# A change to a kernel

A Trainium2 kernel in raw Bass. Each change is traced through the code before it is run; then its result is given, and at the end why.

## The inputs

From the reference program:

~~~python
kernel_name = 'mk_gnn_resnorm_d2_gnn_r8_f3c02a'
~~~

The reference program's inputs, by name, type and shape:

~~~text
x: float32 [1250, 768]
src: int32 [40000]
dst: int32 [40000]
edge_type_3: int32 [40000]
node_type_3: int32 [1250]
L0_gnn_W_fc: float32 [64, 64]
L0_gnn_attn_l: float32 [12, 64]
L0_gnn_attn_r: float32 [12, 64]
L0_gnn_W_res: float32 [64, 64]
L1_gnn_node_emb: float32 [3, 128]
L1_gnn_w_rel1: float32 [3, 896, 896]
L1_gnn_w_root1: float32 [896, 896]
L1_gnn_b1: float32 [896]
L1_gnn_w_rel2: float32 [3, 896, 768]
L1_gnn_w_root2: float32 [896, 768]
L1_gnn_b2: float32 [768]
L1_gnn_w_rel3: float32 [3, 768, 768]
L1_gnn_w_root3: float32 [768, 768]
L1_gnn_b3: float32 [768]
~~~

## The kernel

This version passes the check below. Parts that the changes do not touch are left out, as marked.

~~~python
from contextlib import ExitStack
import concourse.bass as bass
from concourse import mybir
ALU = mybir.AluOpType
ACT = mybir.ActivationFunctionType
AX = mybir.AxisListType
F32 = mybir.dt.float32
F32R = mybir.dt.float32r
BF16 = mybir.dt.bfloat16
FP16 = mybir.dt.float16
I32 = mybir.dt.int32
U16 = mybir.dt.uint16
N = 1250
T = 125
NT = N // T
E = 40000
CH = 125
NCH = E // CH
CG = 4
# ... lines 20 to 22 left out
EJ = NCH // EQ
R = 3
# ... lines 25 to 27 left out
KEY = R * WD
BANK = NT // 2
MAGIC = 12582912.0
EXACT = 4096.0
H = 12
HD = 64
D = H * HD
KX = D // 128
D1 = D + 128
SLOPE = 0.2
EPS = 1e-5
# ... lines 39 to 41 left out
def count_matrices(nc, io, dram, csum, nbr, score_cols, ident):
    with ExitStack() as ctx:
        sb = lambda name, shape, dt: ctx.enter_context(nc.sbuf_tensor(name, shape, dt))
        ps = lambda name, shape, dt: ctx.enter_context(nc.psum_tensor(name, shape, dt))
        sem = lambda name: ctx.enter_context(nc.semaphore(name))
# ... lines 47 to 68 left out
        stage = sb("ct_stage", [T + 1, 2, R, NT, T], F32)
# ... lines 70 to 79 left out
        res = sb("res_tile", [T, 2, D // 2], F32)
        rows = sb("score_rows", [2 * H, T], F32)
# ... lines 82 to 93 left out
        half = sem("csum_half"); summed = sem("summed"); turned_c = sem("turned_c"); tp_free = sem("tp_free")
# ... lines 95 to 105 left out
        block = ctx.enter_context(nc.Block())
        @block.sync
        def _(sp):
# ... lines 109 to 151 left out
        def _(pool):
            nc.gpsimd.memset(u[:], 0.0).then_inc(cleared, 1)
            nc.gpsimd.memset(wresT[:], 0.0).then_inc(cleared, 1)
            nc.gpsimd.iota(iota_rem[:], [[1, T], [0, REM_B]], channel_multiplier=0, allow_small_or_imprecise_dtypes=True).then_inc(consts, 1)
            nc.gpsimd.iota(iota_key[:], [[R * N, NT], [N, R], [1, WD]], channel_multiplier=0, allow_small_or_imprecise_dtypes=True).then_inc(consts, 1)
            nc.gpsimd.iota(minus_w[:], [[-WD, NW]], channel_multiplier=0, allow_small_or_imprecise_dtypes=True).then_inc(consts, 1)
            nc.gpsimd.iota(num[:, 0], [[1, NRUN]], base=1, channel_multiplier=0, allow_small_or_imprecise_dtypes=True).then_inc(consts, 1)
            nc.gpsimd.iota(num[:, 1], [[-1, NRUN]], base=NRUN, channel_multiplier=0, allow_small_or_imprecise_dtypes=True).then_inc(consts, 1)
            nc.gpsimd.iota(wst[:], [[WD - 1, 2]], channel_multiplier=WD, allow_small_or_imprecise_dtypes=True).then_inc(consts, 1)
            nc.gpsimd.memset(oh_rem[:, T], 1.0).then_inc(consts, 1)
            nc.gpsimd.memset(nob[:], NOEDGE).then_inc(consts, 1)
            nc.gpsimd.memset(zero[:], 0.0).then_inc(consts, 1)
            with pool.Fori(0, NT // 2) as tt:
                for b in range(2):
                    tile_staged(pool, tt, b)
                    g = tt * 2 + b
                    pool.wait_ge(csum_kept, g)
                    pool.wait_ge(turned_c, g)
                    nc.gpsimd.tensor_tensor(csf[:], stage[0:T, b, 0], stage[0:T, b, 1], ALU.add).then_inc(half, 1)
                    pool.wait_ge(half, g + 1)
                    nc.gpsimd.tensor_tensor(csf[:], csf[:], stage[0:T, b, 2], ALU.add).then_inc(summed, 1)
        @block.vector
        def _(dve):
# ... lines 175 to 199 left out
            for b in range(2):
                q = slice(b * HD, (b + 1) * HD)
                uq = u[q].rearrange("p k c -> p (k c)")
                for m in range(2):
                    at = m * H + b
# ... lines 205 to 262 left out
        def _(act):
# ... lines 264 to 268 left out
            def keep_products(g):
                act.wait_ge(proj_done, g + 1)
                act.wait_ge(proj_out, g * 32)
                at = score_cols[:, :, bass.ds(g, 1), :]
# ... lines 273 to 312 left out
        def _(pe):
            pe.wait_ge(keyed, 2)
            for m, ed in enumerate((rem[:], key[:])):
                for q in range(EQ):
                    ins = nc.tensor.transpose(tp[0:CH, m, q * EJ:(q + 1) * EJ], ed[:, q], ident[0:EJ, 0:EJ])
# ... lines 318 to 320 left out
            nc.tensor.transpose(sc[:, 1, 0:HD], wres2[:].rearrange("e b d -> e (b d)"),
                                ident[0:HD, 0:HD]).then_inc(small_turned, 1)
# ... lines 323 to 334 left out
            def window(tt, w):
                p = w % 2
                wi = tt * (2 * WT) + w
                lo, hi = run_range(pe, wi)
# ... lines 339 to 341 left out
                with pe.Fori(lo, hi) as q:
                    n = pe.snap(items)
                    for b in range(CG):
                        pe.wait_ge(oh_ready[b], n + 1)
                        for m in range(2):
                            ins = nc.tensor.matmul(win[:, p, m, 0:BANK * KEY], oh_rem[:, :, bass.ds(q * CG + b, 1)].rearrange("e s c -> e (s c)"),
                                                   oh_key[:, b, m * BANK * KEY:(m + 1) * BANK * KEY],
                                                   start=False, stop=False, skip_group_check=True)
                        ins.then_inc(oh_used[b], 1)
                    pe.reg_add(items, items, 1)
                zeros_onto(p, 1, False).then_inc(win_full[p], 1)
            def turn_x(g):
                pe.wait_ge(x_in, g * 16 + 16)
                if not (isinstance(g, int) and g == 0):
                    pe.wait_ge(tp_free, g * 3 - 3)
                for k in range(KX):
                    ins = nc.tensor.transpose(tp[:, k // 3, (k % 3) * T:(k % 3 + 1) * T],
                                              xs[:, k * 128:(k + 1) * 128], ident[0:T, 0:T])
                ins.then_inc(xt_turned, 1)
            def products(g):
# ... lines 362 to 368 left out
                for k in range(KX):
                    ins = nc.tensor.matmul(sc[0:2 * H, 1, 0:T], u[:, k], xT[:, k // 3, k % 3],
                                           start=k == 0, stop=k == KX - 1)
                ins.then_inc(proj_done, 1)
            def turn_sum(tt, b, last=False):
# ... lines 374 to 377 left out
                for s in range(NT):
                    ins = nc.tensor.transpose(tp[0:T, s // 4, (s % 4) * T:(s % 4 + 1) * T], csf[:, s],
                                              ident[0:T, 0:T])
                ins.then_inc(turned_c, 1)
# ... lines 382 to 390 left out
            with pe.Fori(0, NT // 2 - 1) as tt:
# ... lines 392 to 398 left out
def identity(nc, ident):
    with nc.semaphore("id_zero") as id_zero, nc.semaphore("id_done") as id_done, nc.Block() as block:
        @block.gpsimd
        def _(pool):
            nc.gpsimd.memset(ident[:], 0.0).then_inc(id_zero, 1)
# ... lines 404 to 410 stand in the diff
        a1 = sb("a1_all", [T, 2, N], F32)
# ... lines 412 to 418 stand in the diff
        block = ctx.enter_context(nc.Block())
        @block.sync
        def _(sp):
            sp.dma_start(rows[:, 0], dram["scores"][1]).then_inc(a2_in, 16)
            for h in range(H):
                if h >= 2:
# ... lines 425 to 440 stand in the diff
                    nc.vector.tensor_tensor_reduce(junk[:, t % 2], a1[:, h % 2], nbr[:, t], 1.0, -3e38,
                                                   ALU.subtract, ALU.max, tops[:, t, h:h + 1]).then_inc(maxed, 1)
            dve.wait_ge(turned, 1)
            for m, k in enumerate((4, 4, 2)):
                nc.vector.tensor_copy(rows[:, 1, m * 4 * T:(m * 4 + k) * T], pm[0:H, m, 0:k * T]).then_inc(dv, 1)
            dve.wait_ge(dv, 3)
            dve.wait_ge(a2_in, 16)
            nc.vector.tensor_tensor(rows[:, 2], rows[:, 0], rows[:, 1], ALU.add).then_inc(dv, 1)
            dve.wait_ge(dv, 4)
            nc.vector.scalar_tensor_tensor(out=rows[:, 1], in0=rows[:, 2], scalar=SLOPE, in1=rows[:, 2],
                                           op0=ALU.mult, op1=ALU.max).then_inc(dv, 1)
            dve.wait_ge(dv, 5)
            nc.vector.tensor_tensor(rows[:, 2], rows[:, 0], rows[:, 1], ALU.subtract)
            nc.vector.scalar_tensor_tensor(out=rows[:, 3], in0=rows[:, 0], scalar=SLOPE, in1=rows[:, 1],
# ... lines 455 to 460 stand in the diff
            ins.then_inc(turned, 1)
def attention_sum(nc, io, dram, x, res, score_cols, csum, ident):
    with ExitStack() as ctx:
        sb = lambda name, shape, dt: ctx.enter_context(nc.sbuf_tensor(name, shape, dt))
        ps = lambda name, shape, dt: ctx.enter_context(nc.psum_tensor(name, shape, dt))
        sem = lambda name: ctx.enter_context(nc.semaphore(name))
        uv = sb("uv", [T, 2, 2, N], F32)
        ex = sb("ex", [T, 2, 2, N], F32)
        pw = sb("pw", [T, 2, N], F32)
        xh = sb("xh", [T, 2, NT, HD + 1], F32)
        oT = sb("oT", [HD + 1, N], F32)
# ... lines 472 to 484 left out
        block = ctx.enter_context(nc.Block())
        @block.sync
        def _(sp):
            sp.dma_start(wfc[:], io["L0_gnn_W_fc"]).then_inc(w_in, 16)
            with sp.Fori(0, H // 2) as hh:
                for b in range(2):
                    sp.wait_ge(uv_used[b], hh)
                    for m in range(2):
                        sp.dma_start(uv[:, b, m], dram["uv"][m, bass.ds(hh * 2 + b, 1), :].to_broadcast([T, N])
                                     ).then_inc(uv_in[b], 16)
        @block.gpsimd
        def _(pool):
            nc.gpsimd.memset(wfcT[:], 0.0).then_inc(w_clear, 1)
            nc.gpsimd.memset(xh[:], 1.0).then_inc(w_clear, 1)
            pool.wait_ge(w_clear, 2)
            with pool.Fori(0, H // 2) as hh:
                for b in range(2):
                    pool.wait_ge(o_full[b], hh)
                    nc.gpsimd.tensor_copy(xh[:, b, :, 0:HD], x[:, :, bass.ds((hh * 2 + b) * HD, HD)]
                                          ).then_inc(xh_ready[b], 1)
        @block.scalar
        def _(act):
            def keep_sum(hh, b):
                act.wait_ge(o_full[b], hh + 1)
                act.wait_ge(f_full, hh * 2 + b)
                for c, (o, w) in enumerate(ROWS):
                    nc.scalar.copy(oT[:, o:o + w], po[:, b, c, 0:w]).then_inc(o_kept, 1)
            def head(hh, b, before=None):
                act.wait_ge(uv_in[b], hh * 32 + 32)
                for s in range(NT):
                    if s == 2 and before:
                        keep_sum(*before)
                    act.wait_ge(p_ready, (hh * 2 + b) * NT + s - (s > 0 or b > 0))
                    for m in range(2):
                        ins = nc.scalar.activation(ex[:, s % 2, m], uv[:, b, m], ACT.Exp,
                                                   bias=score_cols[:, m, s, bass.ds(hh * 2 + b, 1)])
                        ins.then_inc(e_ready, 1)
                nc.scalar.drain().then_inc(uv_used[b], 1)
            run_heads(act, head, keep_sum)
        @block.vector
        def _(dve):
# ... lines 526 to 529 left out
            def divide(hh, b):
# ... lines 531 to 535 left out
                nc.vector.reciprocal(rden[:], den[:]).then_inc(dn, 1)
                dve.wait_ge(dn, g * 2 + 2)
                for t in range(NT):
                    at = res[:, t, bass.ds(g * HD, HD)]
                    nc.vector.scalar_tensor_tensor(out=at, in0=sums[:, t // 5, t % 5, 0:HD],
                                                   scalar=rden[:, t // 5, t % 5:t % 5 + 1], in1=at,
                                                   op0=ALU.mult, op1=ALU.add).then_inc(f_used, 1)
            def head(hh, b, before=None):
                for s in range(NT):
# ... lines 545 to 551 left out
                    nc.vector.scalar_tensor_tensor(out=pw[:, s % 2], in0=ex[:, s % 2, 0], scalar=CAP, in1=csum[:, s, :],
                                                   op0=ALU.min, op1=ALU.mult).then_inc(p_ready, 1)
            run_heads(dve, head, divide)
        @block.tensor
        def _(pe):
            pe.wait_ge(w_in, 16)
            nc.tensor.transpose(pf[0:HD, 0, 0:HD], wfc[:], ident[0:HD, 0:HD]).then_inc(w_turned, 1)
            pe.wait_ge(w_kept, 2)
            def turn(hh, b):
                g = hh * 2 + b
                pe.wait_ge(o_kept, g * 3 + 3)
                pe.wait_ge(f_used, g * NT)
                for t in range(NT):
                    ins = nc.tensor.matmul(pf[:, t // 5, (t % 5) * (HD + 1):(t % 5 + 1) * (HD + 1)],
                                           oT[:, t * T:(t + 1) * T], wfcT[:], start=True, stop=True)
                ins.then_inc(f_full, 1)
            def head(hh, b, before=None):
                pe.wait_ge(xh_ready[b], hh + 1)
                for s in range(NT):
                    if s == 4 and before:
                        turn(*before)
                    pe.wait_ge(p_ready, (hh * 2 + b) * NT + s + 1)
                    for c, (o, w) in enumerate(ROWS):
                        ins = nc.tensor.matmul(po[:, b, c, 0:w], xh[:, b, s, :], pw[:, s % 2, o:o + w],
                                               start=s == 0, stop=s == NT - 1)
                    ins.then_inc(p_used, 1)
                pe.drain().then_inc(o_full[b], 1)
            run_heads(pe, head, turn)
def run_heads(eng, head, after):
    head(0, 0)
    with eng.Fori(0, H // 2 - 1) as hh:
        head(hh, 1, (hh, 0))
# ... lines 584 to 700 stand in the diff
        self.typed = n == 0
        self.KT = din // 128
        self.S = NG * self.KT
        self.fills = [(self.KT + 1) // 2, self.KT // 2]
        self.before = before
        self.steps = before.steps + (R + 1) * before.S if before else 0
# ... lines 707 to 723 stand in the diff
        ct_in = [sem(f"ct_in{b}") for b in range(3)]
# ... lines 725 to 730 stand in the diff
            def load(L, q, src, k):
                sp.wait_ge(w_lo_done, L.weights + q * L.KT + k - (k > 0))
                sp.dma_start(w_raw[:, k % 2, 0:L.dout], src).then_inc(w_in[k % 2], 16)
            for L in PLANS:
                w_root, w_rel = io[f"L1_gnn_w_root{L.n + 1}"], io[f"L1_gnn_w_rel{L.n + 1}"]
                if L.before:
                    sp.wait_ge(out_done, L.before.outs + NT)
                sp.dma_start(bc[:, 0:L.dout], io[f"L1_gnn_b{L.n + 1}"].rearrange("(a n) -> a n", a=1)
                             .to_broadcast([T, L.dout])).then_inc(bias_in, 16)
                for k in range(L.KT):
                    load(L, 0, w_root[k * 128:(k + 1) * 128, :], k)
# ... lines 742 to 749 stand in the diff
                        pool.wait_ge(agg_done, L.steps + (r * NG + (3, 4, NG + 1, NG + 2, NG)[g]) * L.KT)
                        pool.dma_start(ct[:, CT_SLOT[g]].bitcast(F32),
                                       dram["ct"][bass.ds(r, 1), g].rearrange("a (s p) d -> (a p) s d", p=T)
# ... lines 753 to 763 stand in the diff
                    fill = (L.n * R + r) * CT_USES[slot] + (g // 2 if slot < 2 else 0)
                    pe.wait_ge(ct_in[slot], (fill + 1) * 16)
                f = slice(k * 128, (k + 1) * 128)
                typed = L.typed and k == L.KT - 1
                rows = R if typed else 128
                left = (lambda s: [hot[:, s]]) if typed else (lambda s: [h_hi[:, s, f], h_lo[:, s, f]])
                if r is None:
                    pairs = [(h, identr[:, j]) for j in range(2) for h in left(2 * g + j)]
                else:
                    pairs = [(h, ct[:, CT_SLOT[g], s]) for s in range(NT) for h in left(s)]
                for i, (a, b) in enumerate(pairs):
                    if not exact:
                        a, b = f32(a), f32(b)
                    ins = nc.tensor.matmul(pa[0:rows, n % 2, 0:GP], a, b, start=i == 0, stop=i == len(pairs) - 1)
                ins.then_inc(agg_done, 1)
            def product(L, q, n, r, exact):
                g, k = divmod(n, L.KT)
                typed = L.typed and k == L.KT - 1
                if g == 0 and typed:
                    b = k % 2
                    pe.wait_ge(w_in[b], (L.filled[b] + q * L.fills[b] + k // 2 + 1) * 16)
                    if r is not None:
                        pe.wait_ge(w_lo_done, L.weights + q * L.KT)
                    for c in range(2):
                        ins = nc.tensor.matmul(pw[:, c, 0:L.half], embT[:], w_raw[:, b, c * L.half:(c + 1) * L.half],
                                               start=True, stop=True)
                    ins.then_inc(emb_w, 1)
# ... lines 791 to 806 stand in the diff
            def sweep(L, q, r=None, exact=True):
                aggregate(L, q, 0, r, exact)
                for n in range(L.S):
                    if n + 1 < L.S:
                        aggregate(L, q, n + 1, r, exact)
                    product(L, q, n, r, exact)
            big = pe.alloc_register("big_counts")
            pe.reg_load(big, many[0:1, 0:1])
            for L in PLANS:
                sweep(L, 0)
                with pe.Fori(0, R) as r:
                    with pe.If_eq(big, 0):
                        sweep(L, r + 1, r)
                    with pe.Else():
# ... lines 821 to 834 stand in the diff
                        b = k % 2
                        if root and L.before:
                            P = L.before
                            act.wait_ge(prod_done, L.steps - P.KT + min(k, P.KT - 1) + 1)
                        if not root:
                            act.wait_ge(prod_done, L.steps + (q * NG - 1) * L.KT + k + 1)
                        if L.typed and k == L.KT - 1:
                            act.wait_ge(emb_w, q + 1)
                            nc.scalar.copy(w_hi[0:R, k, 0:L.dout].rearrange("p (c n) -> p c n", c=2),
                                           pw[:, :, 0:L.half]).then_inc(w_hi_done, 1)
# ... lines 845 to 871 stand in the diff
                    t = 2 * g + j
                    at = acc[:, t, 0:L.dout].rearrange("p (c n) -> p c n", c=2)
# ... lines 874 to 887 stand in the diff
                        dve.wait_ge(w_hi_done, L.weights + q * L.KT + k + 1)
                        if L.typed and k == L.KT - 1:
                            halves = lambda ap: ap.rearrange("p (c n) -> p c n", c=2)
                            nc.vector.tensor_tensor(halves(w_lo[0:R, k, 0:L.dout]), pw[:, :, 0:L.half],
                                                    halves(w_hi[0:R, k, 0:L.dout].bitcast(F32)),
                                                    ALU.subtract).then_inc(w_lo_done, 1)
# ... lines 894 to 903 stand in the diff
                                            g_hi[0:rows, n % 3].bitcast(F32), ALU.subtract).then_inc(lo_done, 1)
                    if k == 0 and g > 0:
                        output(L, q, g - 1, r)
# ... lines 907 to 954 stand in the diff
def kernel(**inputs):
    import numpy as np
    import concourse.bacc as bacc
    from concourse.bass_utils import run_bass_kernel_spmd
    nc = bacc.Bacc("TRN2", target_bir_lowering=False, num_devices=1)
    arrays = {f"in_{n}_dram": np.ascontiguousarray(inputs[n]) for n in _INS}
    io = {n: nc.dram_tensor(f"in_{n}_dram", arrays[f"in_{n}_dram"].shape,
                            mybir.dt.from_np(arrays[f"in_{n}_dram"].dtype), kind="ExternalInput").ap() for n in _INS}
    out = nc.dram_tensor("out_0_dram", (N, D), F32, kind="ExternalOutput").ap()
    build(nc, io, out)
    return run_bass_kernel_spmd(nc, [arrays], core_ids=[0]).results[0]["out_0_dram"]
~~~

## The check

Each version is built for the chip and then run in the instruction-level simulator with its race detector on. The run must end, and the outputs must be finite and agree with the reference within bounds. A version can fail by a data race, a semaphore race, a deadlock, NaN or inf, wrong values, a read of memory that it has not written, or a refusal by the build. The simulator fills memory that was never written with NaN and refuses most reads of bytes that still belong to an earlier tile. The race detector takes semaphore waits and drains, with what follows from them, as order. Queue order serves between TensorE's matmuls and transposes, except in the row-tile case below; on another engine it does not order a compute instruction's write after an earlier compute instruction's read, whatever the distance. It also counts as data races, when nothing orders them, two engines on one PSUM bank and 32-partition quadrant, reads included; two matmuls from different row tiles of one tiling mode into one bank and quadrant; and two Pool instructions in which different Q7 cores both read or both write the same 16 partitions, the cores being counted from each operand's start partition. A wait on an engine's compute instruction covers its earlier compute instructions. Most reads of SBUF or PSUM bytes last written under another tensor's name are refused, padding included.

## Change 1, to the kernel above

~~~diff
--- before.py
+++ after.py
@@ -404,7 +404,8 @@
             pool.wait_ge(id_zero, 1)
             nc.gpsimd.affine_select(out=ident[:], in_=ident[:], compare_op=ALU.not_equal, fill=1.0, base=0,
                                     pattern=[[-1, 128]], channel_multiplier=1).then_inc(id_done, 1)
-def attention_maxima(nc, io, dram, x, res, nbr, ident):
+def attention_maxima(nc, io, dram, x, res, nbr, node, ident):
+    identr, inv, hot, embT, many = node
     with ExitStack() as ctx:
         sb = lambda name, shape, dt: ctx.enter_context(nc.sbuf_tensor(name, shape, dt))
         sem = lambda name: ctx.enter_context(nc.semaphore(name))
@@ -412,7 +413,18 @@
         junk = sb("junk", [T, 2, N], F32)
         tops = sb("tops", [T, NT, H], F32)
         rows = sb("rows_b2", [H, 4, N], F32)
+        nt = sb("nt", [T, NT], I32)
+        ntf = sb("ntf", [T, NT], F32)
+        kind = sb("kind", [T, NT, R], F32)
+        emb = sb("emb", [R, 128], F32)
+        part = sb("deg_part", [NT * R, NT, T], F32)
+        deg = sb("deg", [NT * R, T], F32)
+        top_col = sb("top_col", [T, 1], F32)
+        top = sb("top", [1, 1], F32)
         pm = ctx.enter_context(nc.psum_tensor("pm", [128, 3, 512], F32))
+        pd = ctx.enter_context(nc.psum_tensor("pdeg", [128, 512], F32))
+        small_in = sem("small_in"); kinds = sem("kinds"); dc = sem("dv_c0"); deg_sum = sem("deg_sum")
+        deg_turned = sem("deg_turned"); most_in = sem("most_in")
         a1_in = [sem(f"a1_in{b}") for b in range(2)]
         maxed = sem("maxed"); x_in = sem("x_in_b2")
         a2_in = sem("a2_in"); turned = sem("tops_turned"); dv = sem("dv_b2"); uv_out = sem("uv_out")
@@ -425,16 +437,45 @@
                     sp.wait_ge(maxed, (h - 1) * NT)
                 sp.dma_start(a1[:, h % 2], dram["scores"][0, h:h + 1, :].to_broadcast([T, N])).then_inc(a1_in[h % 2], 16)
                 if h == 1:
+                    with nc.allow_non_contiguous_dma(reason="1250 numbers"):
+                        sp.dma_start(nt[:], io["node_type_3"].rearrange("(t p) -> p t", p=T)).then_inc(small_in, 16)
+                    sp.dma_start(emb[:], io["L1_gnn_node_emb"]).then_inc(small_in, 16)
+                    sp.dma_start(part[:], dram["deg"].rearrange("t (r s d) -> (t r) s d", r=R, s=NT)).then_inc(small_in, 16)
                     sp.dma_start(x, io["x"].rearrange("(t p) f -> p t f", p=T)).then_inc(x_in, 16)
-                    sp.dma_start(res[:], dram["res"].rearrange("(t p) f -> p t f", p=T)).then_inc(x_in, 16)
+                    sp.dma_start(res, dram["res"].rearrange("(t p) f -> p t f", p=T)).then_inc(x_in, 16)
             sp.wait_ge(x_in, 32)
             sp.wait_ge(dv, 6)
             sp.dma_start(dram["uv"].rearrange("m h n -> h m n"), rows[:, 2:4]).then_inc(uv_out, 16)
             sp.wait_ge(uv_out, 16)
+        @block.gpsimd
+        def _(pool):
+            nc.gpsimd.iota(kind[:], [[0, NT], [1, R]], channel_multiplier=0, allow_small_or_imprecise_dtypes=True).then_inc(kinds, 1)
+        def node_tables(dve):
+            dve.wait_ge(small_in, 48)
+            dve.wait_ge(kinds, 1)
+            nc.vector.tensor_copy(ntf[:], nt[:]).then_inc(dc, 1)
+            dve.wait_ge(dc, 1)
+            nc.vector.tensor_tensor(hot[:], kind[:], ntf[:, :, None].to_broadcast([T, NT, R]), ALU.is_equal)
+            nc.vector.tensor_reduce(deg[:], part[:].rearrange("q s d -> q d s"), AX.X, ALU.add).then_inc(deg_sum, 1)
+            for j in range(2):
+                nc.vector.tensor_copy(identr[:, j, j * T:(j + 1) * T], ident[0:T, 0:T])
+                nc.vector.tensor_scalar(identr[:, j, (1 - j) * T:(2 - j) * T], ident[0:T, 0:T], 0.0, None, ALU.mult)
+            dve.wait_ge(deg_turned, 1)
+            nc.vector.tensor_copy(embT[:], pd[:, 64:64 + R])
+            nc.vector.tensor_scalar(inv[:], pd[0:T, 0:NT * R], 1.0, None, ALU.max).then_inc(dc, 1)
+            nc.vector.tensor_reduce(top_col[:], pd[0:T, 0:NT * R], AX.X, ALU.max).then_inc(most_in, 1)
+            dve.wait_ge(dc, 2)
+            nc.vector.reciprocal(inv[:], inv[:])
+            dve.wait_ge(deg_turned, 2)
+            nc.vector.tensor_reduce(top[:], pd[0:1, 128:128 + T], AX.X, ALU.max).then_inc(dc, 1)
+            dve.wait_ge(dc, 3)
+            nc.vector.tensor_scalar(many[:], top[:], EXACT, None, ALU.is_gt)
         @block.vector
         def _(dve):
             for h in range(H):
                 dve.wait_ge(a1_in[h % 2], (h // 2 + 1) * 16)
+                if h == 1:
+                    node_tables(dve)
                 for t in range(NT):
                     if h or t >= 2:
                         dve.wait_ge(maxed, h * NT + t - 1)
@@ -455,6 +496,12 @@
                                            op0=ALU.mult, op1=ALU.subtract).then_inc(dv, 1)
         @block.tensor
         def _(pe):
+            pe.wait_ge(small_in, 48)
+            nc.tensor.transpose(pd[:, 64:64 + R], emb[:], ident[0:R, 0:R])
+            pe.wait_ge(deg_sum, 1)
+            nc.tensor.transpose(pd[0:T, 0:NT * R], deg[:], ident[0:NT * R, 0:NT * R]).then_inc(deg_turned, 1)
+            pe.wait_ge(most_in, 1)
+            nc.tensor.transpose(pd[0:1, 128:128 + T], top_col[:], ident[0:T, 0:T]).then_inc(deg_turned, 1)
             pe.wait_ge(maxed, H * NT)
             for t in range(NT):
                 ins = nc.tensor.transpose(pm[0:H, t // 4, (t % 4) * T:(t % 4 + 1) * T], tops[:, t, :], ident[0:T, 0:T])
@@ -584,117 +631,10 @@
         head(hh + 1, 0, (hh, 1))
     head(H // 2 - 1, 1, (H // 2 - 1, 0))
     after(H // 2 - 1, 1)
-def norm_tiles(nc, x, res, dram, name):
-    with ExitStack() as ctx:
-        sb = lambda n, shape, dt: ctx.enter_context(nc.sbuf_tensor(n + name, shape, dt))
-        sem = lambda n: ctx.enter_context(nc.semaphore(n + name))
-        st = sb("st", [T, NT, 2, 6], F32)
-        mv = sb("mv", [T, NT, 2], F32)
-        ve = sb("ve", [T, 3, NT], F32)
-        added = sem("ln_added"); stats = sem("ln_stats"); aggr = sem("ln_aggr"); ve_s = sem("ln_ve")
-        rooted = sem("ln_rooted"); normed = sem("ln_normed"); out_s = sem("ln_out")
-        block = ctx.enter_context(nc.Block())
-        @block.vector
-        def _(dve):
-            for t in range(NT):
-                nc.vector.scalar_tensor_tensor(out=x[:, t], in0=res[:, t, 0:D], scalar=0.0, in1=x[:, t],
-                                               op0=ALU.max, op1=ALU.add).then_inc(added, 1)
-            for t in range(NT):
-                dve.wait_ge(added, t + 1)
-                for m in range(2):
-                    nc.vector.bn_stats(st[:, t, m], x[:, t, m * 384:(m + 1) * 384]).then_inc(stats, 1)
-            for t in range(NT):
-                dve.wait_ge(stats, 2 * t + 2)
-                nc.vector.bn_aggr(mv[:, t], st[:, t]).then_inc(aggr, 1)
-            dve.wait_ge(aggr, NT)
-            nc.vector.tensor_scalar(ve[:, 0], mv[:, :, 1], EPS, None, ALU.add).then_inc(ve_s, 1)
-            dve.wait_ge(rooted, 1)
-            nc.vector.reciprocal(ve[:, 2], ve[:, 1]).then_inc(ve_s, 1)
-            dve.wait_ge(ve_s, 2)
-            for t in range(NT):
-                nc.vector.tensor_scalar(x[:, t], x[:, t], mv[:, t, 0:1], ve[:, 2, t:t + 1], ALU.subtract,
-                                        ALU.mult).then_inc(normed, 1)
-        @block.scalar
-        def _(act):
-            act.wait_ge(ve_s, 1)
-            nc.scalar.activation(ve[:, 1], ve[:, 0], ACT.Sqrt).then_inc(rooted, 1)
-        @block.sync
-        def _(sp):
-            for t in range(NT):
-                sp.wait_ge(normed, t + 1)
-                sp.dma_start(dram[t * T:(t + 1) * T, :], x[:, t]).then_inc(out_s, 16)
-            sp.wait_ge(out_s, 16 * NT)
 GP = 2 * T
 NG = N // GP
 CT_SLOT = [0, 1, 0, 1, 2]
 CT_USES = [2, 2, 1]
-def node_state(nc, io, dram, h_hi, h_lo, acc, hot, embT, identr, inv, many, ident):
-    with ExitStack() as ctx:
-        sb = lambda name, shape, dt: ctx.enter_context(nc.sbuf_tensor(name, shape, dt))
-        sem = lambda name: ctx.enter_context(nc.semaphore(name))
-        nt = sb("nt", [T, NT], I32)
-        ntf = sb("ntf", [T, NT], F32)
-        kind = sb("kind", [T, NT, R], F32)
-        emb = sb("emb", [R, 128], F32)
-        part = sb("deg_part", [NT * R, NT, T], F32)
-        deg = sb("deg", [NT * R, T], F32)
-        top_col = sb("top_col", [T, 1], F32)
-        top = sb("top", [1, 1], F32)
-        pd = ctx.enter_context(nc.psum_tensor("pdeg", [128, 512], F32))
-        small_in = sem("small_in"); x_in = [sem(f"x1_in{b}") for b in range(2)]; kinds = sem("kinds")
-        dv = sem("dv_c0"); deg_sum = sem("deg_sum"); deg_turned = sem("deg_turned"); most_in = sem("most_in")
-        hi = sem("hi_c0"); lo = sem("lo_c0")
-        block = ctx.enter_context(nc.Block())
-        @block.sync
-        def _(sp):
-            with nc.allow_non_contiguous_dma(reason="1250 numbers"):
-                sp.dma_start(nt[:], io["node_type_3"].rearrange("(t p) -> p t", p=T)).then_inc(small_in, 16)
-            sp.dma_start(emb[:], io["L1_gnn_node_emb"]).then_inc(small_in, 16)
-            sp.dma_start(part[:], dram["deg"].rearrange("t (r s d) -> (t r) s d", r=R, s=NT)).then_inc(small_in, 16)
-            for b in range(2):
-                sp.dma_start(acc[:, b * 5:b * 5 + 5, 0:D],
-                             dram["x1"][b * 5 * T:(b + 1) * 5 * T, :].rearrange("(t p) f -> p t f", p=T)).then_inc(x_in[b], 16)
-        @block.gpsimd
-        def _(pool):
-            nc.gpsimd.iota(kind[:], [[0, NT], [1, R]], channel_multiplier=0, allow_small_or_imprecise_dtypes=True).then_inc(kinds, 1)
-        @block.tensor
-        def _(pe):
-            pe.wait_ge(small_in, 48)
-            nc.tensor.transpose(pd[:, 64:64 + R], emb[:], ident[0:R, 0:R])
-            pe.wait_ge(deg_sum, 1)
-            nc.tensor.transpose(pd[0:T, 0:NT * R], deg[:], ident[0:NT * R, 0:NT * R]).then_inc(deg_turned, 1)
-            pe.wait_ge(most_in, 1)
-            nc.tensor.transpose(pd[0:1, 128:128 + T], top_col[:], ident[0:T, 0:T]).then_inc(deg_turned, 1)
-        @block.vector
-        def _(dve):
-            dve.wait_ge(small_in, 48)
-            dve.wait_ge(kinds, 1)
-            nc.vector.tensor_copy(ntf[:], nt[:]).then_inc(dv, 1)
-            dve.wait_ge(dv, 1)
-            nc.vector.tensor_tensor(hot[:], kind[:], ntf[:, :, None].to_broadcast([T, NT, R]), ALU.is_equal)
-            nc.vector.tensor_reduce(deg[:], part[:].rearrange("q s d -> q d s"), AX.X, ALU.add).then_inc(deg_sum, 1)
-            dve.wait_ge(deg_turned, 1)
-            nc.vector.tensor_copy(embT[:], pd[:, 64:64 + R])
-            nc.vector.tensor_scalar(inv[:], pd[0:T, 0:NT * R], 1.0, None, ALU.max).then_inc(dv, 1)
-            nc.vector.tensor_reduce(top_col[:], pd[0:T, 0:NT * R], AX.X, ALU.max).then_inc(most_in, 1)
-            dve.wait_ge(dv, 2)
-            nc.vector.reciprocal(inv[:], inv[:]).then_inc(dv, 1)
-            for j in range(2):
-                nc.vector.tensor_copy(identr[:, j, j * T:(j + 1) * T], ident[0:T, 0:T])
-                nc.vector.tensor_scalar(identr[:, j, (1 - j) * T:(2 - j) * T], ident[0:T, 0:T], 0.0, None, ALU.mult)
-            dve.wait_ge(deg_turned, 2)
-            nc.vector.tensor_reduce(top[:], pd[0:1, 128:128 + T], AX.X, ALU.max).then_inc(dv, 1)
-            dve.wait_ge(dv, 4)
-            nc.vector.tensor_scalar(many[:], top[:], EXACT, None, ALU.is_gt)
-            for t in range(NT):
-                dve.wait_ge(hi, t + 1)
-                nc.vector.tensor_tensor(h_lo[:, t, 0:D], acc[:, t, 0:D], h_hi[:, t, 0:D].bitcast(F32),
-                                        ALU.subtract).then_inc(lo, 1)
-        @block.scalar
-        def _(act):
-            for t in range(NT):
-                act.wait_ge(x_in[t // 5], 16)
-                nc.scalar.copy(h_hi[:, t, 0:D], acc[:, t, 0:D]).then_inc(hi, 1)
 class Plan:
     def __init__(self, n, din, dout, before=None):
         self.n, self.dout, self.half = n, dout, dout // 2
@@ -707,17 +647,22 @@
         self.weights = before.weights + (R + 1) * before.KT if before else 0
         self.filled = [before.filled[b] + (R + 1) * before.fills[b] if before else 0 for b in range(2)]
         self.outs = n * (R + 1) * NT
-        self.turned = (n - 1) * NT
+        self.turned = n * NT
 PLANS = []
 for _n, (_din, _dout) in enumerate(((D1, D1), (D1, D), (D, D))):
     PLANS.append(Plan(_n, _din, _dout, PLANS[-1] if PLANS else None))
-def rgcn_layers(nc, io, dram, bufs):
-    h_hi, h_lo, hot, embT, acc, w_hi, w_lo, w_raw, g_hi, g_lo, ct, bc, identr, inv, many = bufs
+def rgcn_layers(nc, io, dram, out, bufs):
+    f32 = lambda ap: ap.bitcast(F32)
+    h_hi, h_lo, hot, embT, acc, w_hi, w_lo, w_raw, g_hi, g_lo, ct, bc, identr, inv, many, res, back = bufs
     with ExitStack() as ctx:
         sem = lambda name: ctx.enter_context(nc.semaphore(name))
         pa = ctx.enter_context(nc.psum_tensor("pa", [128, 2, 512], F32))
-        pp = ctx.enter_context(nc.psum_tensor("pp", [T, 2, 2, 512], F32))
-        pw = ctx.enter_context(nc.psum_tensor("emb_w_sum", [R, 2, 512], F32))
+        pp = ctx.enter_context(nc.psum_tensor("pp", [T, 3, 2, 512], F32))
+        pw = pp[0:R, 2]
+        sb = lambda name, shape: ctx.enter_context(nc.sbuf_tensor(name, shape, F32))
+        st = sb("norm_stats", [T, 2, 2, 6])
+        mv = sb("norm_mean_var", [T, 2, 2])
+        ve = sb("norm_var_eps", [T, 3, 2])
         bias_in = sem("bias_in")
         w_in = [sem(f"w_raw_in{b}") for b in range(2)]
         w_hi_done = sem("w_hi_done"); w_lo_done = sem("w_lo_done"); emb_w = sem("emb_w")
@@ -725,6 +670,8 @@
         agg_done = sem("agg_done"); hi_done = sem("g_hi_done"); lo_done = sem("g_lo_done")
         prod_done = sem("prod_done"); out_done = sem("out_done")
         h_hi_done = sem("h_hi_done"); h_lo_done = sem("h_lo_done")
+        norm_dv = sem("norm_dv"); rooted = sem("norm_rooted"); normed = sem("normed"); x1_out = [sem(f"x1_out{b}") for b in range(2)]
+        back_in = sem("x1_back"); out_out = sem("out_out")
         block = ctx.enter_context(nc.Block())
         @block.sync
         def _(sp):
@@ -742,8 +689,27 @@
                 with sp.Fori(0, R) as r:
                     for k in range(L.KT):
                         load(L, r + 1, w_rel[bass.ds(r, 1), k * 128:(k + 1) * 128, :].rearrange("a p n -> (a p) n"), k)
+            sp.wait_ge(prod_done, PLANS[2].steps)
+            for b in range(2):
+                sp.wait_ge(x1_out[b], 32 * ((NG + 1 - b) // 2))
+            for g in range(NG):
+                sp.wait_ge(out_out, 32 * g)
+                for j in range(2):
+                    t = 2 * g + j
+                    sp.dma_start(back[j], dram["x1"][t * T:(t + 1) * T, :]).then_inc(back_in, 16)
+                for j in range(2):
+                    t = 2 * g + j
+                    sp.wait_ge(normed, NT + t + 1)
+                    sp.dma_start(out[t * T:(t + 1) * T, :], back[j]).then_inc(out_out, 16)
+            sp.wait_ge(out_out, 16 * NT)
         @block.gpsimd
         def _(pool):
+            for g in range(NG):
+                if g >= 2:
+                    pool.wait_ge(x1_out[g % 2], 32 * (g // 2))
+                for t in range(2 * g, 2 * g + 2):
+                    pool.wait_ge(normed, t + 1)
+                    pool.dma_start(dram["x1"][t * T:(t + 1) * T, :], acc[:, t, 0:D]).then_inc(x1_out[g % 2], 16)
             for L in PLANS:
                 with pool.Fori(0, R) as r:
                     for g in range(NG):
@@ -753,11 +719,10 @@
                                        ).then_inc(ct_in[CT_SLOT[g]], 16)
         @block.tensor
         def _(pe):
-            f32 = lambda ap: ap.bitcast(F32)
             def aggregate(L, q, n, r, exact):
                 g, k = divmod(n, L.KT)
                 pe.wait_ge(lo_done, L.steps + q * L.S + n - (n > 0))
-                if r is None and k == 0 and L.before:
+                if r is None and k == 0:
                     pe.wait_ge(h_lo_done, L.turned + 2 * g + 2)
                 if r is not None and k == 0:
                     slot = CT_SLOT[g]
@@ -791,16 +756,17 @@
                 pe.wait_ge(lo_done, L.steps + q * L.S + n + 1)
                 if g == 0:
                     pe.wait_ge(w_lo_done, L.weights + q * L.KT + k + 1)
-                if k == 0:
-                    pe.wait_ge(out_done, L.outs + (q * NG + g) * 2)
                 rows = R if typed else 128
                 parts = [(g_hi, w_hi), (g_hi, w_lo), (g_lo, w_hi)]
                 if typed and exact:
                     parts.pop()
                 for j in range(2):
+                    t = 2 * g + j
+                    if k == 0:
+                        pe.wait_ge(out_done, L.outs + q * NT + (t - 2 if t > 2 else 0))
                     for i, (gm, wm) in enumerate(parts):
                         for c in range(2):
-                            ins = nc.tensor.matmul(pp[:, j, c, 0:L.half], gm[0:rows, n % 3, j * T:(j + 1) * T],
+                            ins = nc.tensor.matmul(pp[:, t % 3, c, 0:L.half], gm[0:rows, n % 3, j * T:(j + 1) * T],
                                                    wm[0:rows, k, c * L.half:(c + 1) * L.half],
                                                    start=k == 0 and i == 0, stop=k == L.KT - 1 and i == len(parts) - 1)
                 ins.then_inc(prod_done, 1)
@@ -821,14 +787,20 @@
                         sweep(L, r + 1, r, False)
         @block.scalar
         def _(act):
+            def root_of_variance(i):
+                act.wait_ge(norm_dv, i * 10 + 9)
+                nc.scalar.activation(ve[:, 1], ve[:, 0], ACT.Sqrt).then_inc(rooted, 1)
             def turn(L, g):
                 for t in range(2 * g, 2 * g + 2):
-                    act.wait_ge(agg_done, L.steps)
-                    act.wait_ge(out_done, L.outs - NT + t + 1)
-                    nc.scalar.activation(h_hi[:, t, 0:L.before.dout], acc[:, t, 0:L.before.dout],
-                                         ACT.Relu).then_inc(h_hi_done, 1)
-            def sweep(L, q):
-                root = isinstance(q, int)
+                    if L.before:
+                        act.wait_ge(agg_done, L.steps)
+                        act.wait_ge(out_done, L.outs - NT + t + 1)
+                        nc.scalar.activation(h_hi[:, t, 0:L.before.dout], acc[:, t, 0:L.before.dout],
+                                             ACT.Relu).then_inc(h_hi_done, 1)
+                    else:
+                        act.wait_ge(normed, t + 1)
+                        nc.scalar.copy(h_hi[:, t, 0:D], acc[:, t, 0:D]).then_inc(h_hi_done, 1)
+            def sweep(L, q, root=False, final=False):
                 for n in range(L.S):
                     g, k = divmod(n, L.KT)
                     if g == 0:
@@ -845,27 +817,71 @@
                         else:
                             act.wait_ge(w_in[b], (L.filled[b] + q * L.fills[b] + k // 2 + 1) * 16)
                             nc.scalar.copy(w_hi[:, k, 0:L.dout], w_raw[:, b, 0:L.dout]).then_inc(w_hi_done, 1)
-                    if root and L.before and k == 0 and g == 0:
+                    if root and n == 0:
+                        if not L.before:
+                            root_of_variance(0)
                         turn(L, 0)
-                    if root and L.before and k == 2 and g + 1 < NG:
-                        turn(L, g + 1)
+                    if root and g + 1 < NG:
+                        if not L.before and k == 4:
+                            root_of_variance(g + 1)
+                        if k == (2 if L.before else 5):
+                            turn(L, g + 1)
+                    if final and g and k == 4:
+                        root_of_variance(NG + g - 1)
                     rows = R if L.typed and k == L.KT - 1 else 128
                     act.wait_ge(agg_done, L.steps + q * L.S + n + 1)
                     act.wait_ge(prod_done, L.steps + q * L.S + (n - 2 if n >= 3 else 0))
                     nc.scalar.copy(g_hi[0:rows, n % 3], pa[0:rows, n % 2, 0:GP]).then_inc(hi_done, 1)
             for L in PLANS:
-                sweep(L, 0)
-                with act.Fori(0, R) as r:
+                sweep(L, 0, root=True)
+                final = L is PLANS[-1]
+                with act.Fori(0, R - final) as r:
                     sweep(L, r + 1)
+                if final:
+                    sweep(L, R, final=True)
+                    root_of_variance(2 * NG - 1)
         @block.vector
         def _(dve):
+            def normalize(i, stage, tiles, more):
+                c = i * 10
+                if stage < 2:
+                    j = stage
+                    nc.vector.scalar_tensor_tensor(out=tiles[j], in0=more[j], scalar=0.0, in1=tiles[j],
+                                                   op0=ALU.max, op1=ALU.add).then_inc(norm_dv, 1)
+                    dve.wait_ge(norm_dv, c + j * 3 + 1)
+                    for m in range(2):
+                        nc.vector.bn_stats(st[:, j, m], tiles[j][:, m * 384:(m + 1) * 384]).then_inc(norm_dv, 1)
+                elif stage == 2:
+                    dve.wait_ge(norm_dv, c + 6)
+                    for j in range(2):
+                        nc.vector.bn_aggr(mv[:, j], st[:, j]).then_inc(norm_dv, 1)
+                    dve.wait_ge(norm_dv, c + 8)
+                    nc.vector.tensor_scalar(ve[:, 0], mv[:, :, 1], EPS, None, ALU.add).then_inc(norm_dv, 1)
+                else:
+                    dve.wait_ge(rooted, i + 1)
+                    nc.vector.reciprocal(ve[:, 2], ve[:, 1]).then_inc(norm_dv, 1)
+                    dve.wait_ge(norm_dv, c + 10)
+                    for j in range(2):
+                        nc.vector.tensor_scalar(tiles[j], tiles[j], mv[:, j, 0:1], ve[:, 2, j:j + 1],
+                                                ALU.subtract, ALU.mult).then_inc(normed, 1)
+            def first_norm(g, stage):
+                at = range(2 * g, 2 * g + 2)
+                normalize(g, stage, [acc[:, t, 0:D] for t in at], [res[:, t] for t in at])
+            def last_norm(g, stage):
+                if stage == 0:
+                    dve.wait_ge(back_in, 32 * (g + 1))
+                normalize(NG + g, stage, back, [acc[:, t, 0:D] for t in range(2 * g, 2 * g + 2)])
             def turn(L, g):
                 for t in range(2 * g, 2 * g + 2):
                     dve.wait_ge(h_hi_done, L.turned + t + 1)
-                    P = L.before
-                    nc.vector.scalar_tensor_tensor(out=h_lo[:, t, 0:P.dout], in0=acc[:, t, 0:P.dout], scalar=0.0,
-                                                   in1=h_hi[:, t, 0:P.dout].bitcast(F32), op0=ALU.max,
-                                                   op1=ALU.subtract).then_inc(h_lo_done, 1)
+                    if L.before:
+                        P = L.before
+                        nc.vector.scalar_tensor_tensor(out=h_lo[:, t, 0:P.dout], in0=acc[:, t, 0:P.dout], scalar=0.0,
+                                                       in1=f32(h_hi[:, t, 0:P.dout]), op0=ALU.max,
+                                                       op1=ALU.subtract).then_inc(h_lo_done, 1)
+                    else:
+                        nc.vector.tensor_tensor(h_lo[:, t, 0:D], acc[:, t, 0:D], f32(h_hi[:, t, 0:D]),
+                                                ALU.subtract).then_inc(h_lo_done, 1)
             def output(L, q, g, r):
                 dve.wait_ge(prod_done, L.steps + (q * NG + g + 1) * L.KT)
                 for j in range(2):
@@ -874,14 +890,16 @@
                     if r is None:
                         if j == 0 and g == 0:
                             dve.wait_ge(bias_in, 16 * (L.n + 1))
-                        nc.vector.tensor_tensor(at, pp[:, j, :, 0:L.half],
+                        if not L.before:
+                            dve.wait_ge(x1_out[g % 2], 32 * (g // 2 + 1))
+                        nc.vector.tensor_tensor(at, pp[:, t % 3, :, 0:L.half],
                                                 bc[:, 0:L.dout].rearrange("p (c n) -> p c n", c=2),
                                                 ALU.add).then_inc(out_done, 1)
                     else:
-                        nc.vector.scalar_tensor_tensor(out=at, in0=pp[:, j, :, 0:L.half],
+                        nc.vector.scalar_tensor_tensor(out=at, in0=pp[:, t % 3, :, 0:L.half],
                                                        scalar=inv[:, bass.ds(r + t * R, 1)],
                                                        in1=at, op0=ALU.mult, op1=ALU.add).then_inc(out_done, 1)
-            def sweep(L, q, r=None):
+            def sweep(L, q, r=None, final=False):
                 for n in range(L.S):
                     g, k = divmod(n, L.KT)
                     if g == 0:
@@ -894,10 +912,18 @@
                         else:
                             nc.vector.tensor_tensor(w_lo[:, k, 0:L.dout], w_raw[:, k % 2, 0:L.dout],
                                                     w_hi[:, k, 0:L.dout].bitcast(F32), ALU.subtract).then_inc(w_lo_done, 1)
-                    if r is None and L.before and k == 0 and g == 0:
+                    if r is None and n == 0:
+                        if not L.before:
+                            for stage in range(4):
+                                first_norm(0, stage)
                         turn(L, 0)
-                    if r is None and L.before and k == 2 and g + 1 < NG:
-                        turn(L, g + 1)
+                    if r is None and g + 1 < NG:
+                        if not L.before and 1 <= k <= 4:
+                            first_norm(g + 1, k - 1)
+                        if k == (2 if L.before else 5):
+                            turn(L, g + 1)
+                    if final and g and 1 <= k <= 4:
+                        last_norm(g - 1, k - 1)
                     rows = R if L.typed and k == L.KT - 1 else 128
                     dve.wait_ge(hi_done, L.steps + q * L.S + n + 1)
                     nc.vector.tensor_tensor(g_lo[0:rows, n % 3], pa[0:rows, n % 2, 0:GP],
@@ -907,48 +933,48 @@
                 output(L, q, NG - 1, r)
             for L in PLANS:
                 sweep(L, 0)
-                with dve.Fori(0, R) as r:
+                final = L is PLANS[-1]
+                with dve.Fori(0, R - final) as r:
                     sweep(L, r + 1, r)
-def load_rows(nc, x, dram):
-    with nc.semaphore("x_back") as x_back, nc.Block() as block:
-        @block.sync
-        def _(sp):
-            sp.dma_start(x[:], dram.rearrange("(t p) f -> p t f", p=T)).then_inc(x_back, 16)
-            sp.wait_ge(x_back, 16)
+                if final:
+                    sweep(L, R, R - 1, final=True)
+                    for stage in range(4):
+                        last_norm(NG - 1, stage)
 def build(nc, io, out):
     dram = {name: nc.dram_tensor("s_" + name, list(shape), F32, kind="Internal").ap() for name, shape in {
         "ends": (2, NCH), "ct": (R, NG, N, GP), "deg": (NT, R * NT * T), "scores": (2, H, N), "uv": (2, H, N),
         "x1": (N, D),
         "res": (N, D)}.items()}
     sb = nc.sbuf_tensor
-    with sb("ident", [128, 128], F32) as ident:
+    with ExitStack() as ctx:
+        t = lambda name, shape, dt=F32: ctx.enter_context(sb(name, shape, dt))
+        ident = t("ident", [128, 128])
         identity(nc, ident)
-        with (sb("csum", [T, NT, N], U16) as csum, sb("nbr", [T, NT, N], BF16) as nbr,
-              sb("score_cols", [T, 2, NT, H], F32) as score_cols):
-            count_matrices(nc, io, dram, csum, nbr, score_cols, ident)
-            with sb("x", [T, NT, D], F32) as x_all, sb("res", [T, NT, D], F32) as res:
-                x = x_all[:]
-                attention_maxima(nc, io, dram, x, res, nbr, ident)
-                attention_sum(nc, io, dram, x, res, score_cols, csum, ident)
-                norm_tiles(nc, x, res, dram["x1"], "_1")
-        with sb("acc", [T, NT, D1], F32) as acc:
-            with ExitStack() as ctx:
-                t = lambda name, shape, dt=F32: ctx.enter_context(nc.sbuf_tensor(name, shape, dt))
-                h_hi = t("h_hi", [T, NT, D1], F32R)
-                h_lo = t("h_lo", [T, NT, D1], F32R)
-                identr = t("identr", [T, 2, GP], F32R)
-                inv = t("inv", [T, NT * R])
-                hot = t("hot", [T, NT, R], F32R)
-                embT = t("embT", [128, R])
-                many = t("many", [1, 1], I32)
-                node_state(nc, io, dram, h_hi, h_lo, acc, hot, embT, identr, inv, many, ident)
-                rgcn_layers(nc, io, dram, (
-                    h_hi, h_lo, hot, embT, acc, t("w_hi", [128, D1 // 128, D1], F32R), t("w_lo", [128, D1 // 128, D1], F32R),
-                    t("w_raw", [128, 2, D1]), t("g_hi", [128, 3, GP], F32R), t("g_lo", [128, 3, GP], F32R),
-                    t("ct_in", [T, 3, NT, GP], F32R), t("bias_rows", [T, D1]), identr, inv, many))
-            with sb("x1", [T, NT, D], F32) as x1:
-                load_rows(nc, x1, dram["x1"])
-                norm_tiles(nc, x1, acc, out, "_2")
+        with sb("csum", [128, 2 * D1 * D1 // 128], U16) as c, sb("nbr", [128, 2 * D1 * D1 // 128], BF16) as m:
+            csum, nbr = (a[0:T, 0:NT * N].rearrange("p (t n) -> p t n", t=NT) for a in (c, m))
+        with (sb("under_hi", [128, D // 128, D1], F32), sb("back0", [128, D1], F32) as back0,
+              sb("under_lo", [128, D // 128, D1], F32), sb("back1", [128, D1], F32) as back1):
+            back = [b[0:T, 0:D] for b in (back0, back1)]
+        w_hi = t("w_hi", [128, D1 // 128, D1], F32R)
+        w_lo = t("w_lo", [128, D1 // 128, D1], F32R)
+        score_cols = t("score_cols", [T, 2, NT, H])
+        count_matrices(nc, io, dram, csum, nbr, score_cols, ident)
+        acc = t("acc", [T, NT, D1])
+        with sb("res", [T, NT, D1], F32) as res_place:
+            res = res_place[:, :, 0:D]
+        h_lo = t("h_lo", [T, NT, D1], F32R)
+        identr = t("identr", [T, 2, GP], F32R)
+        inv = t("inv", [T, NT * R])
+        hot = t("hot", [T, NT, R], F32R)
+        embT = t("embT", [128, R])
+        many = t("many", [1, 1], I32)
+        x = acc[:, :, 0:D]
+        attention_maxima(nc, io, dram, x, res, nbr, (identr, inv, hot, embT, many), ident)
+        attention_sum(nc, io, dram, x, res, score_cols, csum, ident)
+        rgcn_layers(nc, io, dram, out, (
+            t("h_hi", [T, NT, D1], F32R), h_lo, hot, embT, acc, w_hi, w_lo,
+            t("w_raw", [128, 2, D1]), t("g_hi", [128, 3, GP], F32R), t("g_lo", [128, 3, GP], F32R),
+            t("ct_in", [T, 3, NT, GP], F32R), t("bias_rows", [T, D1]), identr, inv, many, res, back))
 _INS = ["x", "src", "dst", "edge_type_3", "node_type_3", "L0_gnn_W_fc", "L0_gnn_attn_l", "L0_gnn_attn_r",
         "L0_gnn_W_res", "L1_gnn_node_emb", "L1_gnn_w_rel1", "L1_gnn_w_root1", "L1_gnn_b1", "L1_gnn_w_rel2",
         "L1_gnn_w_root2", "L1_gnn_b2", "L1_gnn_w_rel3", "L1_gnn_w_root3", "L1_gnn_b3"]
~~~

### Trace

1. The diff in order.
   - `attention_maxima` takes `node`, gains nt, ntf, kind, emb, part, deg, top_col, top, PSUM `pd` and six semaphores. SP gets three small DMAs at h==1, Pool an iota, DVE `node_tables`, PE three transposes.
   - `norm_tiles`, `node_state` and `load_rows` go.
   - `turned = n*NT`. `pp` gets 3 slots, `pw = pp[0:R, 2]`, and st, mv and ve become shared.
   - SP gets the tail that loads `back` and stores `out`. Pool stores x1.
   - PE waits on h_lo in layer 0 too and indexes `pp` by t % 3.
   - ACT gets `root_of_variance`. DVE gets `normalize`, `first_norm` and `last_norm`. The last sweep is peeled.
   - `build` overlays csum/w_hi, nbr/w_lo, res/h_lo, and back/slot 6 of w_hi and w_lo.

2. Overlay addresses, D1 = 896. csum is 2·896·896/128 = 12544 elements of 2 B = 25088 B, and w_hi is 7·896·4 = 25088 B. NT·N = 12500 fits in 12544. under_hi is 6·3584 = 21504 B, so back0 is exactly `w_hi[:, 6]`, and back1 is `w_lo[:, 6]`. res and h_lo are both 35840 B with equal row pitch. Every view stays inside its tensor.

3. Space in `rgcn_layers`: ident 512 + w_hi/w_lo 50176 + score_cols 960 + acc 35840 + h_lo 35840 + identr 2000 + inv 120 + hot 120 + embT 12 + many 4 = 125584. Then h_hi 35840 + w_raw 7168 + g_hi/g_lo 6000 + ct 30000 + bias 3584 = 82592, making 208176. Statistics add 96+16+24 = 136, total 208312. The Trainium skill's SBUF page gives 224−16 KiB, about 208 KiB, leaving about 4,500 B, more than small rounding needs. `count_matrices` grows by 176 B, and its total cannot be formed from the printed lines. PSUM is pa 2 + pp 6 = 8 banks, exactly full.

4. `node_tables`. dc runs 1 (ntf), 2 (inv), 3 (top), and the waits 1, 2, 3 match. PE waits small_in 48, then deg_sum 1. DVE reads `pd` after deg_turned 1. PE's third transpose writes the same bank after most_in 1, which also covers the earlier embT and inv reads. DVE reads again after deg_turned 2. There is no cycle: PE's `maxed` wait comes after these. Whether the `deg` store finished earlier is decided in left-out lines.

5. Is `norm_dv` counted correctly? Per i: stage 0 gives 3, stage 1 reaches 6, the two bn_aggr reach 8, ve reaches 9, reciprocal 10. Waits are c+1, c+4, c+6, c+8, ACT i·10+9, then c+10. For i=0 ACT waits 9. For i=9 it waits 99, produced by the last stage 2. The reuse of mv after the previous `tensor_scalar` reads is covered, because the next i waits on a later DVE instruction at c+1. ACT's rewrite of ve[:,1] follows a wait that covers the prior reciprocal.

6. Do ACT and DVE interleave without a cycle in layer 0? DVE runs stages 0..3 at k=1..4, ACT takes the root at k=4, and both turn at k=5. DVE's stage 2 at k=3 precedes its hi_done wait. ACT finishes hi at k=3, then takes the root. DVE's stage 3 at k=4 waits rooted g+2, which ACT issues before its agg wait. PE's aggregate(7g+7) needs h_lo of g+1, done at k=5. This proceeds. At g=0, ACT's weight copies run before each of these, and DVE follows in the same order.

7. res and h_lo share bytes. Stage j reads `res[:, t]`, and the norm_dv wait after it completes that read before `turn` writes `h_lo[:, t]` at the same place. Layer 0's `output` writes acc[:, t] after x1_out: g=0 needs 32, g=2 needs 64, g=4 needs 96. Pool gates g=2 on 32, so these totals cannot be filled by later DMAs. The DVE read for h_lo is covered through h_lo_done, PE and prod_done.

8. `pp` slots. Tile t waits out_done base + t−2. t=3 needs 1, which is tile 0; t=9 needs 7, which includes tile 6. Tile 2g−1 sits in the third slot while 2g and 2g+1 are open. `pw` uses slot 2 at g=0, k=6. Tile 8 of the last sweep was drained by the k=0 wait, and tile 2 starts only after w_lo_done 7, which covers ACT's and DVE's reads.

9. SP tail. `prod_done >= PLANS[2].steps` ends every use of slot 6, since layer 3 has KT=6. x1_out 96 and 64 cover all x1 stores. For g=0 it loads both back tiles, raising back_in to 32. For g=1 it waits out_out 32 first. `normed` NT+t+1 matches ten earlier increments.

10. Who orders the other operand of `last_norm`, `acc[:, t, 0:D]`? In the last sweep at n=6 (g=1, k=0) DVE does `wait_ge(hi_done, ...)`, g_lo, then `output(L, q, 0, r)`, which writes acc[:,0] and acc[:,1] with `.then_inc(out_done, 1)`. At k=1 the printed order is `last_norm(0, 0)` before the next hi_done wait. Its only wait is `dve.wait_ge(back_in, 32 * (g + 1))`, here 32.

11. Does back_in 32 imply output 0? SP's loads wait on prod_done of the earlier layers, x1_out and out_out 0, none of which follows this output. For g=3, back_in 128 needs out_out 96, hence normed of group 2, still before output 3. At the end, `output(L, q, NG-1, r)` is followed by `last_norm(4, 0)`: back_in 160 needs out_out 128, again earlier. PE's out_done waits do not hold DVE. So the `scalar_tensor_tensor` reading acc[:, 2g] has no wait that covers the write made two DVE instructions before.

12. Could queue order serve? The Trainium skill's VectorE page says the DRAIN does not make a same-engine read after write safe and asks for a semaphore. It also measured that one intervening DVE op removes the stale read, and here the tile 2g+1 output intervenes. The check takes only waits and drains as order, with queue order granted to TensorE. Other DVE reads in this version are guarded, such as norm_dv c+1 and h_hi_done in `turn`. Stage 1's read at k=2 is covered by the norm_dv wait in between, so the exposure is stage 0 alone.

13. Weighing: layout, counts, slots and tail close. One access remains open on every group of the last sweep: DVE's output write to acc[:, 2g] against stage 0's read. Values would probably be right, so a detector report is the likely failure. The residual doubt is whether the detector accepts a read after write over one intervening instruction. The forecast is a data race on `acc`.

Verdict before the run: it fails with a data race (chance of passing: 42 in 100).

### Result

The version failed with a data race.

~~~text
RaceCondition: Single-core race (core 0)
READ(acc) without proper synchronization with prior op WRITE(acc) which is DVE instruction #1871, but this READ is only synchronized with DVE instructions through #1869.
Prior Instruction I-17407 : DVE TensorScalarPtr wait:S[prod_done]>=376 out=[dt.float32@acc_set:[[8960, 125], [1, 768]]] in=[dt.float32@pp_set:[[3072, 125], [512, 2], [1, 384]], dt.float32@inv_set+2:[[30, 125], [1, 1]], dt.float32@acc_set:[[8960, 125], [1, 768]]] op0=AluOpType.mult reverse0=False op1=AluOpType.add reverse1=False apply_transpose=False is_tensor_scalar_addr=False is_scalar_tensor_tensor=True is_tensor_tensor_scan=False negate_second_output=False  update:S[out_done]++1
Current Instruction I-17410 : DVE TensorScalarPtr wait:S[x1_back]>=32 out=[dt.float32@back0_set:[[896, 125], [1, 768]]] in=[dt.float32@acc_set:[[8960, 125], [1, 768]], 0, dt.float32@back0_set:[[896, 125], [1, 768]]] op0=AluOpType.max reverse0=False op1=AluOpType.add reverse1=False apply_transpose=False is_tensor_scalar_addr=False is_scalar_tensor_tensor=True is_tensor_tensor_scan=False negate_second_output=False  update:S[norm_dv]++1
~~~

## Trying a fix

Step 11 found it: I-17407 is `output`'s write of tile 0 in the last sweep (280 + 96 = 376 in `prod_done`), and I-17410 is stage 0 of `last_norm(0, 0)`, whose only wait, on `back_in`, covers DVE through #1869, not #1871.

~~~diff
--- before.py
+++ after.py
@@ -871,4 +871,5 @@
                 if stage == 0:
                     dve.wait_ge(back_in, 32 * (g + 1))
+                    dve.wait_ge(out_done, PLANS[2].outs + R * NT + 2 * g + 2)
                 normalize(NG + g, stage, back, [acc[:, t, 0:D] for t in range(2 * g, 2 * g + 2)])
             def turn(L, g):
~~~

Before the last sweep `out_done` reaches 80 + 30 = 110, and `output` of group g brings it to 112 + 2g. The new wait asks exactly that, so it covers both tiles of all five groups, ending at 120. DVE has already issued those increments, so no cycle arises. The recounted `x1_out`, `back_in` and `normed` waits hold. The remaining risk is a second fault in this last tail, which the first run never reached. Chance of passing: 87 in 100.

The patched version passed the check.

The run confirms that one wait per group closes the race and that no second fault follows; the patched version was not run on a chip. The patch cures the fault with a completion wait before the read. At stage 0 it also waits for tile 2g+1, which stage 0 does not read; a count one lower would cover the write of tile 2g. One statement above the patch needs correcting: the wait on `back_in` does not cover DVE through #1869. For g=0 SP issues those loads after `prod_done` 280, which says nothing of the last sweep. The cover through #1869 comes from the wait for `prod_done` 376 on I-17407 itself: PE reached that count after its wait on `lo_done` for n=5, and the `g_lo` write of n=5 is the second DVE instruction before I-17407.

## Why change 1 failed

The rule is the check's: waits and drains, with what follows from them, are order, and queue order does not serve between two compute instructions of DVE. In the earlier kernel `norm_tiles` read `acc` in a separate block after `rgcn_layers`, so the end of a block lay between the write and the read.

On a chip the pair has tile 1's output between write and read. The VectorE page measured that one intervening DVE op removes the stale read, so by that measurement only the checker objects; this kernel on a chip is not run.

The trace in hindsight. The forecast was right. Steps 10 and 11 decided it and hold. The message shows the fault for g=0; the other groups were not reported. The doubt in step 13, whether one intervening instruction counts as order, is settled: the detector rejects it. The claim of step 12 that stage 1 is already covered fits the code, since stage 0's wait on `norm_dv` c+1 is for a DVE instruction later than both output writes. Step 4 left the `deg` store to left-out lines, and step 3 could not total `count_matrices`; the patched version shares both, and it passed.

To carry over. When a stage from a separate block is interleaved into the engine that produces its input, check that some wait or drain before each read covers that engine's own last write of those bytes; a wait on the other operand's DMA does so only where that DMA is itself ordered after the write.
